# A change to a kernel

A Trainium2 kernel in Tile. Each change is traced through the code before it is run; then its result is given, and at the end why.

## The inputs

The reference program's inputs, by name, type and shape:

~~~text
x: float32 [32, 128, 56, 56]
L0_conv_dw_weight: float32 [4, 128, 128]
L0_conv_dw_bias: float32 [4, 128]
L0_conv_fc1_w: float32 [33, 128]
L0_conv_fc1_b: float32 [33]
L0_conv_fc2_w: float32 [4, 33]
L0_conv_fc2_b: float32 [4]
L0_conv_ds_weight: float32 [128, 1, 3, 3]
L0_conv_ds_bias: float32 [128]
L1_conv_coeffs: float32 [10]
L2_conv_Wq: float32 [512, 64]
L2_conv_bq: float32 [512]
L2_conv_Wk: float32 [512, 64]
L2_conv_bk: float32 [512]
L2_conv_Wv: float32 [128, 128]
L2_conv_bv: float32 [128]
L2_conv_Wp: float32 [128, 1, 3, 3]
L2_conv_bp: float32 [128]
L3_conv_norm_w: float32 [128]
L3_conv_norm_b: float32 [128]
L3_conv_in_proj_w: float32 [512, 128]
L3_conv_conv_w: float32 [256, 4]
L3_conv_conv_b: float32 [256]
L3_conv_x_proj_w: float32 [40, 256]
L3_conv_dt_proj_w: float32 [256, 8]
L3_conv_dt_proj_b: float32 [256]
L3_conv_A_log: float32 [256, 16]
L3_conv_D: float32 [256]
L3_conv_out_proj_w: float32 [128, 256]
~~~

## The kernel

This version passes the check below.

~~~python
from contextlib import ExitStack
import numpy as np
import concourse.bass as bass
import concourse.tile as tile
from concourse import mybir
from concourse.bass import ds
from concourse.masks import make_identity
from concourse._compat import with_exitstack
F32 = mybir.dt.float32
AF = mybir.ActivationFunctionType
ALU = mybir.AluOpType
AX = mybir.AxisListType
P = 128
H = W = 56
L = H * W
ROWS = 8
CH = ROWS * W
NCH = L // CH
HALO = 5
PW = W + 2 * HALO
UNROLL = 2
KEXP = 4
HID = 33
TEMP = 34.0
DILATIONS = (1, 3, 5)
NSPL = 10
NKNOT = 14
GMIN, GMAX = -2.0, 2.0
SCH = 2 * W * 7
HEADS = 8
GRID = 8
P2 = GRID * GRID
D2 = L // HEADS
ATT_EPS = 1e-7
DI = 2
NST = 16
DTR = 8
DCONV = 4
GN_EPS = 1e-5
LN_EPS = 1e-5
@with_exitstack
def tile_conv_stack(ctx: ExitStack, tc: tile.TileContext, out: bass.AP, x: bass.AP, w: dict):
    nc = tc.nc
    B = x.shape[0]
    const = ctx.enter_context(tc.tile_pool(name="const", bufs=1))
    xpool = ctx.enter_context(tc.tile_pool(name="xpool", bufs=2))
    big = ctx.enter_context(tc.tile_pool(name="big", bufs=2))
    small = ctx.enter_context(tc.tile_pool(name="small", bufs=2))
    tmp = ctx.enter_context(tc.tile_pool(name="tmp", bufs=2))
    spl = ctx.enter_context(tc.tile_pool(name="spl", bufs=2))
    attp = ctx.enter_context(tc.tile_pool(name="attp", bufs=1))
    ssm = ctx.enter_context(tc.tile_pool(name="ssm", bufs=2))
    ps_mm = ctx.enter_context(tc.tile_pool(name="ps_mm", bufs=4, space=bass.MemoryType.PSUM))
    ps_bc = ctx.enter_context(tc.tile_pool(name="ps_bc", bufs=2, space=bass.MemoryType.PSUM))
    ps_y = ctx.enter_context(tc.tile_pool(name="ps_y", bufs=1, space=bass.MemoryType.PSUM))
    def load(name, shape, src=None):
        t = const.tile(list(shape), F32, tag=name, name=name)
        nc.sync.dma_start(t[:], w[name] if src is None else src)
        return t
    gmat = load("gmat", [P, P])
    dwT = load("dwT", [P, KEXP, P])
    dwb = load("dwb", [P, KEXP])
    fc1T = load("fc1T", [P, HID])
    fc1b = load("fc1b", [HID, 1])
    fc2T = load("fc2T", [HID, KEXP])
    fc2b = load("fc2b", [P, KEXP], w["fc2b"].to_broadcast([P, KEXP]))
    dsw = load("dsw", [P, 9])
    dsb = load("dsb", [P, 1])
    wqT = load("wqT", [P2 + 1, HEADS * P2])
    wkT = load("wkT", [P2 + 1, HEADS * P2])
    wv = load("wv", [P, P])
    wp = load("wp", [P, 9])
    bp = load("bp", [P, 1])
    normw = load("normw", [P, 1])
    normb = load("normb", [P, 1])
    inT = load("inT", [P, 2 * DI * P])
    convb = load("convb", [P, DI])
    xprojT = load("xprojT", [P, DI, P])
    dtT = load("dtT", [P, DI * P])
    dtb = load("dtb", [P, DI])
    amat = load("alog", [P, DI, NST])
    dvec = load("dvec", [P, DI])
    outT = load("outT", [P, DI, P])
    ident = const.tile([P, P], F32, name="ident")
    make_identity(nc, ident[:])
    jmat = const.tile([P, P], F32, name="jmat")
    nc.vector.memset(jmat[:], 1.0 / P)
    cent = const.tile([P, P], F32, name="cent")
    nc.vector.tensor_sub(cent[:], ident[:], jmat[:])
    mhalf = const.tile([P, 1], F32, name="mhalf")
    nc.vector.memset(mhalf[:], -0.5)
    one = const.tile([P, 1], F32, name="one")
    nc.vector.memset(one[:], 1.0)
    dsdiag = const.tile([P, 9, P], F32, name="dsdiag")
    wpdiag = const.tile([P, 9, P], F32, name="wpdiag")
    for t in range(9):
        nc.vector.tensor_scalar_mul(dsdiag[:, t, :], ident[:], dsw[:, t : t + 1])
        nc.vector.tensor_scalar_mul(wpdiag[:, t, :], ident[:], wp[:, t : t + 1])
    ddiag = const.tile([P, DI, P], F32, name="ddiag")
    for db in range(DI):
        nc.vector.tensor_scalar_mul(ddiag[:, db, :], ident[:], dvec[:, db : db + 1])
    dsbh = const.tile([P, 1], F32, name="dsbh")
    nc.vector.tensor_scalar_mul(dsbh[:], dsb[:], 0.5)
    convbh = const.tile([P, DI], F32, name="convbh")
    nc.vector.tensor_scalar_mul(convbh[:], convb[:], 0.5)
    NM = NKNOT - 2
    cpad = const.tile([P, NSPL + 4], F32, name="cpad")
    nc.vector.memset(cpad[:], 0.0)
    nc.sync.dma_start(cpad[:, 2 : 2 + NSPL], w["coeffs"].to_broadcast([P, NSPL]))
    pc = const.tile([P, NM], F32, name="pc")
    nc.vector.tensor_add(pc[:], cpad[:, 0:NM], cpad[:, 2 : 2 + NM])
    nc.vector.scalar_tensor_tensor(pc[:], cpad[:, 1 : 1 + NM], -2.0, pc[:], ALU.mult, ALU.add)
    nc.vector.tensor_scalar_mul(pc[:], pc[:], 1.0 / 6.0)
    qc = cpad[:, 1 : 1 + NM]
    clast = cpad[:, 1 + NSPL : 2 + NSPL]
    negm = const.tile([P, NM], F32, name="negm")
    for m in range(NM):
        nc.vector.memset(negm[:, m : m + 1], -float(m + 1))
    bv1 = const.tile([P, 2], F32, name="bv1")
    nc.vector.memset(bv1[:], 1.0)
    nc.sync.dma_start(bv1[:, 0:1], w["bv"])
    winT = const.tile([P, DCONV, DI * P], F32, name="winT")
    nc.sync.dma_start(winT[:], w["convwT"].to_broadcast([P, DCONV * DI * P]).rearrange("p (k e) -> p k e", k=DCONV))
    for k in range(DCONV):
        nc.vector.tensor_mul(winT[:, k, :], winT[:, k, :], inT[:, 0 : DI * P])
    wzT = inT[:, DI * P :]
    nc.scalar.activation(amat[:], amat[:], AF.Exp)
    nc.vector.tensor_scalar_mul(amat[:], amat[:], -1.0)
    pad = const.tile([P, PW, PW], F32, name="pad")
    nc.vector.memset(pad[:], 0.0)
    def psum(cols=CH, rows=P):
        t = ps_mm.tile([P, 512], F32, tag="mm", name="mm")
        return t[:rows, :cols]
    def group_stats(xt):
        st = small.tile([P, NCH, 6], F32, tag="st", name="st")
        for j in range(NCH):
            nc.vector.bn_stats(st[:, j, :], xt[:, j * CH : (j + 1) * CH])
        mv = small.tile([P, 2], F32, tag="mv", name="mv")
        nc.vector.bn_aggr(mv[:], st[:].rearrange("p a b -> p (a b)"))
        pm = psum(1)
        nc.tensor.matmul(pm, gmat[:], mv[:, 0:1], start=True, stop=True)
        mg = small.tile([P, 1], F32, tag="mg", name="mg")
        nc.vector.tensor_copy(mg[:], pm)
        dm = small.tile([P, 1], F32, tag="dm", name="dm")
        nc.vector.tensor_sub(dm[:], mv[:, 0:1], mg[:])
        vv = small.tile([P, 1], F32, tag="vv", name="vv")
        nc.vector.scalar_tensor_tensor(vv[:], dm[:], dm[:, 0:1], mv[:, 1:2], ALU.mult, ALU.add)
        pv = psum(1)
        nc.tensor.matmul(pv, gmat[:], vv[:], start=True, stop=True)
        ve = small.tile([P, 1], F32, tag="ve", name="ve")
        nc.vector.tensor_scalar_add(ve[:], pv, GN_EPS)
        rs = small.tile([P, 1], F32, tag="rs", name="rs")
        nc.gpsimd.tensor_tensor(rs[:], ve[:], mhalf[:], ALU.pow)
        return mg, rs, dm
    def normalize(dst, src, mg, rs):
        nc.vector.tensor_scalar(dst, src, mg[:, 0:1], rs[:, 0:1], ALU.subtract, ALU.mult)
    def silu(dst, ps, bias_half):
        v = tmp.tile([P, CH], F32, tag="v", name="v")
        t = tmp.tile([P, CH], F32, tag="t", name="t")
        nc.scalar.activation(v[:], ps, AF.Identity, bias=bias_half, scale=0.5)
        nc.scalar.activation(t[:], ps, AF.Tanh, bias=bias_half, scale=0.5)
        nc.vector.scalar_tensor_tensor(dst, t[:], 1.0, v[:], ALU.add, ALU.mult)
    def depthwise(j, dil, diag):
        ps = psum()
        for t in range(9):
            r0 = HALO + j * ROWS + (t // 3 - 1) * dil
            c0 = HALO + (t % 3 - 1) * dil
            nc.tensor.matmul(
                ps.rearrange("p (r c) -> p r c", c=W),
                diag[:, t, :],
                pad[:, r0 : r0 + ROWS, c0 : c0 + W],
                start=(t == 0),
                stop=(t == 8),
            )
        return ps
    def dynamic_conv(xt):
        mg, rs, dm = group_stats(xt)
        pooled = small.tile([P, 1], F32, tag="pooled", name="pooled")
        nc.vector.tensor_mul(pooled[:], dm[:], rs[:])
        ph = psum(1, HID)
        nc.tensor.matmul(ph, fc1T[:], pooled[:], start=True, stop=True)
        hid = small.tile([HID, 1], F32, tag="hid", name="hid")
        nc.vector.tensor_scalar(hid[:], ph, fc1b[:, 0:1], 0.0, ALU.add, ALU.max)
        pl = psum(KEXP)
        nc.tensor.matmul(pl, hid[:].to_broadcast([HID, P]), fc2T[:], start=True, stop=True)
        att = small.tile([P, KEXP], F32, tag="att", name="att")
        nc.vector.tensor_add(att[:], pl, fc2b[:])
        mx = small.tile([P, 1], F32, tag="mx", name="mx")
        nc.vector.tensor_reduce(mx[:], att[:], AX.X, ALU.max)
        nc.vector.tensor_scalar(att[:], att[:], mx[:, 0:1], 1.0 / TEMP, ALU.subtract, ALU.mult)
        nc.scalar.activation(att[:], att[:], AF.Exp)
        nc.vector.tensor_reduce(mx[:], att[:], AX.X, ALU.add)
        nc.vector.reciprocal(mx[:], mx[:])
        nc.vector.tensor_scalar_mul(att[:], att[:], mx[:, 0:1])
        aggT = small.tile([P, P], F32, tag="aggT", name="aggT")
        nc.vector.tensor_scalar_mul(aggT[:], dwT[:, 0, :], att[:, 0:1])
        for k in range(1, KEXP):
            nc.vector.scalar_tensor_tensor(aggT[:], dwT[:, k, :], att[:, k : k + 1], aggT[:], ALU.mult, ALU.add)
        prod = small.tile([P, KEXP], F32, tag="attb", name="attb")
        nc.vector.tensor_mul(prod[:], att[:], dwb[:])
        aggb = small.tile([P, 1], F32, tag="aggb", name="aggb")
        nc.vector.tensor_reduce(aggb[:], prod[:], AX.X, ALU.add)
        for j in range(NCH):
            xn = tmp.tile([P, CH], F32, tag="xn", name="xn")
            normalize(xn[:], xt[:, j * CH : (j + 1) * CH], mg, rs)
            ps = psum()
            nc.tensor.matmul(ps, aggT[:], xn[:], start=True, stop=True)
            r0 = HALO + j * ROWS
            nc.scalar.activation(
                pad[:, r0 : r0 + ROWS, HALO : HALO + W],
                ps.rearrange("p (r c) -> p r c", c=W),
                AF.Identity,
                bias=aggb[:, 0:1],
            )
        for j in range(NCH):
            cols = slice(j * CH, (j + 1) * CH)
            for dil in DILATIONS:
                ps = depthwise(j, dil, dsdiag)
                g = tmp.tile([P, CH], F32, tag="g", name="g")
                silu(g[:], ps, dsbh[:, 0:1])
                nc.gpsimd.tensor_add(xt[:, cols], xt[:, cols], g[:])
    def spline(xt):
        mg, rs, _ = group_stats(xt)
        for j in range(L // SCH):
            xs = xt[:, j * SCH : (j + 1) * SCH]
            u = spl.tile([P, SCH], F32, tag="u", name="u")
            normalize(u[:], xs, mg, rs)
            nc.vector.tensor_scalar(u[:], u[:], GMIN, GMAX, ALU.max, ALU.min)
            wgt = spl.tile([P, SCH], F32, tag="wgt", name="wgt")
            nc.vector.tensor_scalar(wgt[:], u[:], GMAX, clast, ALU.is_ge, ALU.mult)
            nc.gpsimd.tensor_add(xs, xs, wgt[:])
            nc.vector.tensor_scalar(u[:], u[:], -GMIN, (NKNOT - 1) / (GMAX - GMIN), ALU.add, ALU.mult)
            for m in range(NM):
                hat = spl.tile([P, SCH], F32, tag="hat", name="hat")
                nc.scalar.activation(hat[:], u[:], AF.Abs, bias=negm[:, m : m + 1])
                nc.scalar.activation(hat[:], hat[:], AF.Relu, bias=one[:, 0:1], scale=-1.0)
                wgt = spl.tile([P, SCH], F32, tag="wgt", name="wgt")
                nc.scalar.activation(wgt[:], hat[:], AF.Square)
                nc.vector.tensor_scalar(wgt[:], wgt[:], pc[:, m : m + 1], qc[:, m : m + 1], ALU.mult, ALU.add)
                nc.vector.tensor_mul(wgt[:], wgt[:], hat[:])
                nc.gpsimd.tensor_add(xs, xs, wgt[:])
    def linear_attention(xt):
        mg, rs, _ = group_stats(xt)
        xn = big.tile([P, L + DCONV - 1], F32, tag="big", name="xn2")[:, :L]
        normalize(xn, xt[:], mg, rs)
        s1 = attp.tile([P, H * GRID], F32, tag="s1", name="s1")
        nc.vector.tensor_reduce(s1[:], xn.rearrange("p (a b) -> p a b", b=W // GRID), AX.X, ALU.add)
        s2 = attp.tile([P, GRID, GRID], F32, tag="s2", name="s2")
        nc.vector.tensor_reduce(
            s2[:], s1[:].rearrange("p (a r b) -> p a b r", a=GRID, b=GRID), AX.X, ALU.add
        )
        pt = psum(P, P2)
        nc.tensor.transpose(pt, s2[:].rearrange("p a b -> p (a b)"), ident[:])
        poolT = attp.tile([P2 + 1, P], F32, tag="poolT", name="poolT")
        nc.scalar.activation(poolT[:P2, :], pt, AF.Copy, scale=float(GRID * GRID) / L)
        nc.vector.memset(poolT[P2 : P2 + 1, :], 1.0)
        pk = psum(HEADS * P2)
        nc.tensor.matmul(pk, poolT[:], wkT[:], start=True, stop=True)
        k = attp.tile([P, HEADS * P2], F32, tag="k", name="k")
        nc.scalar.activation(k[:], pk, AF.Relu)
        qT = attp.tile([P2, HEADS, P], F32, tag="qT", name="qT")
        for g in range(2):
            pq = psum(4 * P, P2)
            for i in range(4):
                h = 4 * g + i
                nc.tensor.matmul(
                    pq[:, i * P : (i + 1) * P], wqT[:, h * P2 : (h + 1) * P2], poolT[:], start=True, stop=True
                )
            nc.scalar.activation(
                qT[:, 4 * g : 4 * g + 4, :].rearrange("p a b -> p (a b)"), pq, AF.Relu
            )
        pw = psum(HEADS * P2)
        nc.tensor.matmul(pw, wv[:], k[:], start=True, stop=True)
        wk = attp.tile([P, HEADS * P2], F32, tag="wk", name="wk")
        nc.vector.tensor_copy(wk[:], pw)
        pb = psum(2 * HEADS, P2)
        for h in range(HEADS):
            nc.tensor.matmul(
                pb[:, 2 * h : 2 * h + 2], k[:, h * P2 : (h + 1) * P2], bv1[:], start=True, stop=True
            )
        kb = attp.tile([P2, 2 * HEADS], F32, tag="kb", name="kb")
        nc.vector.tensor_copy(kb[:], pb)
        pd = psum(HEADS)
        for h in range(HEADS):
            nc.tensor.matmul(
                pd[:, h : h + 1], qT[:, h, :], kb[:, 2 * h + 1 : 2 * h + 2], start=True, stop=True
            )
        rden = attp.tile([P, HEADS], F32, tag="rden", name="rden")
        nc.vector.tensor_scalar_add(rden[:], pd, ATT_EPS)
        nc.vector.reciprocal(rden[:], rden[:])
        for h in range(HEADS):
            px = psum(D2, P2)
            nc.tensor.matmul(
                px, wk[:, h * P2 : (h + 1) * P2], xn[:, h * D2 : (h + 1) * D2], start=True, stop=True
            )
            kx = attp.tile([P2, D2], F32, tag="kx", name="kx", bufs=2)
            nc.scalar.activation(kx[:], px, AF.Identity, bias=kb[:, 2 * h : 2 * h + 1])
            pa = psum(D2)
            nc.tensor.matmul(pa, qT[:, h, :], kx[:], start=True, stop=True)
            r0 = HALO + h * (D2 // W)
            nc.vector.tensor_scalar_mul(
                pad[:, r0 : r0 + D2 // W, HALO : HALO + W],
                pa.rearrange("p (r c) -> p r c", c=W),
                rden[:, h : h + 1],
            )
        for j in range(NCH):
            cols = slice(j * CH, (j + 1) * CH)
            ps = depthwise(j, 1, wpdiag)
            nc.vector.scalar_tensor_tensor(xt[:, cols], ps, bp[:, 0:1], xt[:, cols], ALU.add, ALU.add)
    def mamba(xt, dst):
        mg, rs, _ = group_stats(xt)
        xn = big.tile([P, L + DCONV - 1], F32, tag="big", name="xn3")
        var = big.tile([P, L + DCONV - 1], F32, tag="big", name="var")[:, :L]
        nc.vector.memset(xn[:, : DCONV - 1], 0.0)
        xc0 = xn[:, DCONV - 1 :]
        for j in range(NCH):
            cols = slice(j * CH, (j + 1) * CH)
            xg = tmp.tile([P, CH], F32, tag="xn", name="xg")
            normalize(xg[:], xt[:, cols], mg, rs)
            pc_ = psum()
            nc.tensor.matmul(pc_, cent[:], xg[:], start=True, stop=True)
            sq = tmp.tile([P, CH], F32, tag="g", name="sq")
            nc.scalar.activation(sq[:], pc_, AF.Square)
            nc.vector.tensor_copy(xc0[:, cols], pc_)
            pv = psum()
            nc.tensor.matmul(pv, jmat[:], sq[:], start=True, stop=True)
            nc.vector.tensor_scalar_add(var[:, cols], pv, LN_EPS)
        nc.scalar.activation(var, var, AF.Ln)
        nc.scalar.activation(var, var, AF.Exp, scale=-0.5)
        nc.vector.tensor_mul(xc0, xc0, var)
        nc.vector.tensor_scalar(xc0, xc0, normw[:, 0:1], normb[:, 0:1], ALU.mult, ALU.add)
        last = small.tile([P, NST, DI], F32, tag="last", name="last")
        for j in range(NCH):
            cols = slice(j * CH, (j + 1) * CH)
            xc = ssm.tile([P, DI, CH], F32, tag="xc", name="xc")
            sz = ssm.tile([P, DI, CH], F32, tag="sz", name="sz")
            for db in range(DI):
                ch = slice(db * P, (db + 1) * P)
                ps = psum()
                for k in range(DCONV):
                    nc.tensor.matmul(
                        ps, winT[:, k, ch], xn[:, j * CH + k : j * CH + k + CH], start=(k == 0), stop=(k == DCONV - 1)
                    )
                silu(xc[:, db, :], ps, convbh[:, db : db + 1])
                ps = psum()
                nc.tensor.matmul(ps, wzT[:, ch], xc0[:, cols], start=True, stop=True)
                silu(sz[:, db, :], ps, 0.0)
            ps = psum()
            for db in range(DI):
                nc.tensor.matmul(ps, xprojT[:, db, :], xc[:, db, :], start=(db == 0), stop=(db == DI - 1))
            dbl = ssm.tile([P, CH], F32, tag="dbl", name="dbl")
            nc.scalar.copy(dbl[:], ps)
            delta = ssm.tile([P, DI, CH], F32, tag="delta", name="delta")
            du = ssm.tile([P, DI, CH], F32, tag="du", name="du")
            for db in range(DI):
                ps = psum()
                nc.tensor.matmul(ps, dtT[:, db * P : (db + 1) * P], dbl[:], start=True, stop=True)
                nc.scalar.activation(du[:, db, :], ps, AF.Abs, bias=dtb[:, db : db + 1])
                nc.vector.tensor_scalar(delta[:, db, :], ps, dtb[:, db : db + 1], 0.0, ALU.add, ALU.max)
            nc.scalar.activation(du[:], du[:], AF.Exp, scale=-1.0)
            nc.scalar.activation(du[:], du[:], AF.Ln, bias=one[:, 0:1])
            nc.vector.tensor_add(delta[:], delta[:], du[:])
            nc.vector.tensor_mul(du[:], delta[:], xc[:])
            py = [ps_y.tile([P, 512], F32, tag=f"y{db}", name=f"y{db}")[:, :CH] for db in range(DI)]
            for db in range(DI):
                nc.tensor.matmul(py[db], ddiag[:, db, :], xc[:, db, :], start=True, stop=False)
            for n in range(NST):
                pb = ps_bc.tile([P, 512], F32, tag="bc", name="pb")[:, :CH]
                nc.tensor.matmul(
                    pb, ident[:, DTR + n : DTR + n + 1].to_broadcast([P, P]), dbl[:], start=True, stop=True
                )
                pcn = ps_bc.tile([P, 512], F32, tag="bc", name="pcn")[:, :CH]
                nc.tensor.matmul(
                    pcn,
                    ident[:, DTR + NST + n : DTR + NST + n + 1].to_broadcast([P, P]),
                    dbl[:],
                    start=True,
                    stop=True,
                )
                cs = ssm.tile([P, CH], F32, tag="cs", name="cs")
                nc.scalar.copy(cs[:], pcn)
                da = ssm.tile([P, DI, CH], F32, tag="da", name="da")
                for db in range(DI):
                    nc.scalar.activation(da[:, db, :], delta[:, db, :], AF.Exp, scale=amat[:, db, n : n + 1])
                dbu = ssm.tile([P, DI, CH], F32, tag="dbu", name="dbu")
                nc.vector.tensor_mul(dbu[:], du[:], pb.unsqueeze(1).to_broadcast([P, DI, CH]))
                hs = ssm.tile([P, DI, CH], F32, tag="hs", name="hs")
                for db in range(DI):
                    nc.vector.tensor_tensor_scan(
                        hs[:, db, :],
                        da[:, db, :],
                        dbu[:, db, :],
                        0.0 if j == 0 else last[:, n, db : db + 1],
                        ALU.mult,
                        ALU.add,
                    )
                if j < NCH - 1:
                    nc.gpsimd.tensor_copy(last[:, n, :], hs[:, :, CH - 1])
                hc = ssm.tile([P, DI, CH], F32, tag="hc", name="hc")
                nc.gpsimd.tensor_mul(hc[:], hs[:], cs[:].unsqueeze(1).to_broadcast([P, DI, CH]))
                for db in range(DI):
                    nc.tensor.matmul(py[db], ident[:], hc[:, db, :], start=False, stop=(n == NST - 1))
            for db in range(DI):
                nc.vector.tensor_mul(sz[:, db, :], sz[:, db, :], py[db])
            ps = psum()
            for db in range(DI):
                nc.tensor.matmul(ps, outT[:, db, :], sz[:, db, :], start=(db == 0), stop=(db == DI - 1))
            nc.vector.tensor_add(xt[:, cols], xt[:, cols], ps)
            nc.sync.dma_start(dst[:, cols], xt[:, cols])
    xv = x.rearrange("b c l -> c b l")
    ov = out.rearrange("b c l -> c b l")
    unroll = UNROLL if B % UNROLL == 0 else 1
    with tc.For_i(0, B, unroll) as i:
        for b in range(unroll):
            xt = xpool.tile([P, L], F32, tag="x", name="x")
            nc.sync.dma_start(xt[:], xv[:, ds(i + b, 1), :].squeeze(1))
            dynamic_conv(xt)
            spline(xt)
            linear_attention(xt)
            mamba(xt, ov[:, ds(i + b, 1), :].squeeze(1))
def _layout(a):
    c = np.ascontiguousarray
    group = np.kron(np.eye(P // 4, dtype=np.float32), np.full((4, 4), 0.25, np.float32))
    def halves(v):
        return c(np.moveaxis(v.reshape((DI, P) + v.shape[1:]), 0, 1))
    def padded(v, rows, cols):
        return c(np.pad(v, ((0, rows - v.shape[0]), (0, cols - v.shape[1]))))
    def biased(v, b):
        return c(np.concatenate([v.T, b[None, :]], 0))
    return {
        "gmat": group,
        "dwT": c(a["L0_conv_dw_weight"].transpose(2, 0, 1)),
        "dwb": c(a["L0_conv_dw_bias"].T),
        "fc1T": c(a["L0_conv_fc1_w"].T),
        "fc1b": a["L0_conv_fc1_b"].reshape(HID, 1),
        "fc2T": c(a["L0_conv_fc2_w"].T),
        "fc2b": a["L0_conv_fc2_b"].reshape(1, KEXP),
        "dsw": a["L0_conv_ds_weight"].reshape(P, 9),
        "dsb": a["L0_conv_ds_bias"].reshape(P, 1),
        "coeffs": a["L1_conv_coeffs"].reshape(1, NSPL),
        "wqT": biased(a["L2_conv_Wq"], a["L2_conv_bq"]),
        "wkT": biased(a["L2_conv_Wk"], a["L2_conv_bk"]),
        "wv": a["L2_conv_Wv"],
        "bv": a["L2_conv_bv"].reshape(P, 1),
        "wp": a["L2_conv_Wp"].reshape(P, 9),
        "bp": a["L2_conv_bp"].reshape(P, 1),
        "normw": a["L3_conv_norm_w"].reshape(P, 1),
        "normb": a["L3_conv_norm_b"].reshape(P, 1),
        "inT": c(a["L3_conv_in_proj_w"].T),
        "convwT": c(a["L3_conv_conv_w"].T).reshape(1, DCONV * DI * P),
        "convb": halves(a["L3_conv_conv_b"]),
        "xprojT": halves(padded(a["L3_conv_x_proj_w"].T, DI * P, P)),
        "dtT": padded(a["L3_conv_dt_proj_w"].T, P, DI * P),
        "dtb": halves(a["L3_conv_dt_proj_b"]),
        "alog": halves(a["L3_conv_A_log"]),
        "dvec": halves(a["L3_conv_D"]),
        "outT": halves(c(a["L3_conv_out_proj_w"].T)),
    }
def kernel(**inputs):
    import concourse.bacc as bacc
    from concourse.bass_utils import run_bass_kernel_spmd
    a = {k: np.asarray(v) for k, v in inputs.items()}
    x = np.ascontiguousarray(a["x"])
    B = x.shape[0]
    arrays = {"x_dram": x.reshape(B, P, L)}
    for k, v in _layout(a).items():
        arrays[f"{k}_dram"] = v
    nc = bacc.Bacc("TRN2", target_bir_lowering=False, num_devices=1)
    aps = {
        k: nc.dram_tensor(k, v.shape, mybir.dt.from_np(v.dtype), kind="ExternalInput").ap() for k, v in arrays.items()
    }
    out = nc.dram_tensor("out_dram", (B, P, L), F32, kind="ExternalOutput").ap()
    w = {k[: -len("_dram")]: v for k, v in aps.items()}
    with tile.TileContext(nc) as tc:
        tile_conv_stack(tc, out, w.pop("x"), w)
    r = run_bass_kernel_spmd(nc, [arrays], core_ids=[0])
    return r.results[0]["out_dram"].reshape(x.shape)
~~~

## The check

Each version is built for the chip and then run in the instruction-level simulator with its race detector on. The run must end, and the outputs must be finite and agree with the reference within bounds. A version can fail by a data race, a semaphore race, a deadlock, NaN or inf, wrong values, a read of memory that it has not written, or a refusal by the build. The simulator fills memory that was never written with NaN and refuses most reads of bytes that still belong to an earlier tile. Tile gives a tile its slot at its first write; tiles of one tag take their slots in the order in which the code first writes them, while other ready work may be reordered; a deadlock over slots is found when the kernel is built.

## Change 1, to the kernel above

~~~diff
--- before.py
+++ after.py
@@ -18,7 +18,7 @@
 NCH = L // CH
 HALO = 5
 PW = W + 2 * HALO
-UNROLL = 2
+UNROLL = 4
 KEXP = 4
 HID = 33
 TEMP = 34.0
@@ -44,7 +44,7 @@
     B = x.shape[0]
     const = ctx.enter_context(tc.tile_pool(name="const", bufs=1))
     xpool = ctx.enter_context(tc.tile_pool(name="xpool", bufs=2))
-    big = ctx.enter_context(tc.tile_pool(name="big", bufs=2))
+    big = ctx.enter_context(tc.tile_pool(name="big", bufs=3))
     small = ctx.enter_context(tc.tile_pool(name="small", bufs=2))
     tmp = ctx.enter_context(tc.tile_pool(name="tmp", bufs=2))
     spl = ctx.enter_context(tc.tile_pool(name="spl", bufs=2))
@@ -212,6 +212,7 @@
                 AF.Identity,
                 bias=aggb[:, 0:1],
             )
+            yield
         for j in range(NCH):
             cols = slice(j * CH, (j + 1) * CH)
             for dil in DILATIONS:
@@ -219,11 +220,12 @@
                 g = tmp.tile([P, CH], F32, tag="g", name="g")
                 silu(g[:], ps, dsbh[:, 0:1])
                 nc.gpsimd.tensor_add(xt[:, cols], xt[:, cols], g[:])
+                yield
     def spline(xt):
         mg, rs, _ = group_stats(xt)
         for j in range(L // SCH):
             xs = xt[:, j * SCH : (j + 1) * SCH]
-            u = spl.tile([P, SCH], F32, tag="u", name="u")
+            u = spl.tile([P, SCH], F32, tag="u", name="u", bufs=1)
             normalize(u[:], xs, mg, rs)
             nc.vector.tensor_scalar(u[:], u[:], GMIN, GMAX, ALU.max, ALU.min)
             wgt = spl.tile([P, SCH], F32, tag="wgt", name="wgt")
@@ -239,15 +241,16 @@
                 nc.vector.tensor_scalar(wgt[:], wgt[:], pc[:, m : m + 1], qc[:, m : m + 1], ALU.mult, ALU.add)
                 nc.vector.tensor_mul(wgt[:], wgt[:], hat[:])
                 nc.gpsimd.tensor_add(xs, xs, wgt[:])
+                yield
     def linear_attention(xt):
         mg, rs, _ = group_stats(xt)
         xn = big.tile([P, L + DCONV - 1], F32, tag="big", name="xn2")[:, :L]
         normalize(xn, xt[:], mg, rs)
-        s1 = attp.tile([P, H * GRID], F32, tag="s1", name="s1")
-        nc.vector.tensor_reduce(s1[:], xn.rearrange("p (a b) -> p a b", b=W // GRID), AX.X, ALU.add)
+        s1 = attp.tile([P, HEADS * P2], F32, tag="k", name="s1")[:, : H * GRID]
+        nc.vector.tensor_reduce(s1, xn.rearrange("p (a b) -> p a b", b=W // GRID), AX.X, ALU.add)
         s2 = attp.tile([P, GRID, GRID], F32, tag="s2", name="s2")
         nc.vector.tensor_reduce(
-            s2[:], s1[:].rearrange("p (a r b) -> p a b r", a=GRID, b=GRID), AX.X, ALU.add
+            s2[:], s1.rearrange("p (a r b) -> p a b r", a=GRID, b=GRID), AX.X, ALU.add
         )
         pt = psum(P, P2)
         nc.tensor.transpose(pt, s2[:].rearrange("p a b -> p (a b)"), ident[:])
@@ -288,6 +291,7 @@
         rden = attp.tile([P, HEADS], F32, tag="rden", name="rden")
         nc.vector.tensor_scalar_add(rden[:], pd, ATT_EPS)
         nc.vector.reciprocal(rden[:], rden[:])
+        yield
         for h in range(HEADS):
             px = psum(D2, P2)
             nc.tensor.matmul(
@@ -303,121 +307,162 @@
                 pa.rearrange("p (r c) -> p r c", c=W),
                 rden[:, h : h + 1],
             )
+            yield
         for j in range(NCH):
             cols = slice(j * CH, (j + 1) * CH)
             ps = depthwise(j, 1, wpdiag)
             nc.vector.scalar_tensor_tensor(xt[:, cols], ps, bp[:, 0:1], xt[:, cols], ALU.add, ALU.add)
-    def mamba(xt, dst):
+            yield
+    def layer_norm(xt):
         mg, rs, _ = group_stats(xt)
         xn = big.tile([P, L + DCONV - 1], F32, tag="big", name="xn3")
         var = big.tile([P, L + DCONV - 1], F32, tag="big", name="var")[:, :L]
         nc.vector.memset(xn[:, : DCONV - 1], 0.0)
-        xc0 = xn[:, DCONV - 1 :]
+        body = xn[:, DCONV - 1 :]
         for j in range(NCH):
             cols = slice(j * CH, (j + 1) * CH)
             xg = tmp.tile([P, CH], F32, tag="xn", name="xg")
             normalize(xg[:], xt[:, cols], mg, rs)
-            pc_ = psum()
-            nc.tensor.matmul(pc_, cent[:], xg[:], start=True, stop=True)
+            pm = psum()
+            nc.tensor.matmul(pm, cent[:], xg[:], start=True, stop=True)
             sq = tmp.tile([P, CH], F32, tag="g", name="sq")
-            nc.scalar.activation(sq[:], pc_, AF.Square)
-            nc.vector.tensor_copy(xc0[:, cols], pc_)
+            nc.scalar.activation(sq[:], pm, AF.Square)
+            nc.vector.tensor_copy(body[:, cols], pm)
             pv = psum()
             nc.tensor.matmul(pv, jmat[:], sq[:], start=True, stop=True)
             nc.vector.tensor_scalar_add(var[:, cols], pv, LN_EPS)
+            yield
         nc.scalar.activation(var, var, AF.Ln)
         nc.scalar.activation(var, var, AF.Exp, scale=-0.5)
-        nc.vector.tensor_mul(xc0, xc0, var)
-        nc.vector.tensor_scalar(xc0, xc0, normw[:, 0:1], normb[:, 0:1], ALU.mult, ALU.add)
-        last = small.tile([P, NST, DI], F32, tag="last", name="last")
-        for j in range(NCH):
-            cols = slice(j * CH, (j + 1) * CH)
-            xc = ssm.tile([P, DI, CH], F32, tag="xc", name="xc")
-            sz = ssm.tile([P, DI, CH], F32, tag="sz", name="sz")
+        nc.vector.tensor_mul(body, body, var)
+        nc.vector.tensor_scalar(body, body, normw[:, 0:1], normb[:, 0:1], ALU.mult, ALU.add)
+        yield
+        return xn
+    def ssm_inputs(xn, j):
+        xc = ssm.tile([P, DI, CH], F32, tag="xc", name="xc")
+        sz = ssm.tile([P, DI, CH], F32, tag="sz", name="sz")
+        for db in range(DI):
+            ch = slice(db * P, (db + 1) * P)
+            ps = psum()
+            for k in range(DCONV):
+                nc.tensor.matmul(
+                    ps, winT[:, k, ch], xn[:, j * CH + k : j * CH + k + CH], start=(k == 0), stop=(k == DCONV - 1)
+                )
+            silu(xc[:, db, :], ps, convbh[:, db : db + 1])
+            yield
+            ps = psum()
+            c0 = j * CH + DCONV - 1
+            nc.tensor.matmul(ps, wzT[:, ch], xn[:, c0 : c0 + CH], start=True, stop=True)
+            silu(sz[:, db, :], ps, 0.0)
+            yield
+        ps = psum()
+        for db in range(DI):
+            nc.tensor.matmul(ps, xprojT[:, db, :], xc[:, db, :], start=(db == 0), stop=(db == DI - 1))
+        dbl = ssm.tile([P, CH], F32, tag="dbl", name="dbl")
+        nc.scalar.copy(dbl[:], ps)
+        yield
+        delta = ssm.tile([P, DI, CH], F32, tag="delta", name="delta")
+        du = ssm.tile([P, DI, CH], F32, tag="du", name="du")
+        for db in range(DI):
+            ps = psum()
+            nc.tensor.matmul(ps, dtT[:, db * P : (db + 1) * P], dbl[:], start=True, stop=True)
+            nc.scalar.activation(du[:, db, :], ps, AF.Abs, bias=dtb[:, db : db + 1])
+            nc.vector.tensor_scalar(delta[:, db, :], ps, dtb[:, db : db + 1], 0.0, ALU.add, ALU.max)
+            yield
+        nc.scalar.activation(du[:], du[:], AF.Exp, scale=-1.0)
+        nc.scalar.activation(du[:], du[:], AF.Ln, bias=one[:, 0:1])
+        nc.vector.tensor_add(delta[:], delta[:], du[:])
+        nc.vector.tensor_mul(du[:], delta[:], xc[:])
+        yield
+        return xc, sz, dbl, delta, du
+    def scan_chunk(xt, dst, last, j, ins, behind):
+        xc, sz, dbl, delta, du = ins
+        cols = slice(j * CH, (j + 1) * CH)
+        py = [ps_y.tile([P, 512], F32, tag=f"y{db}", name=f"y{db}")[:, :CH] for db in range(DI)]
+        for db in range(DI):
+            nc.tensor.matmul(py[db], ddiag[:, db, :], xc[:, db, :], start=True, stop=False)
+        def add_state(hs, n):
             for db in range(DI):
-                ch = slice(db * P, (db + 1) * P)
-                ps = psum()
-                for k in range(DCONV):
-                    nc.tensor.matmul(
-                        ps, winT[:, k, ch], xn[:, j * CH + k : j * CH + k + CH], start=(k == 0), stop=(k == DCONV - 1)
-                    )
-                silu(xc[:, db, :], ps, convbh[:, db : db + 1])
-                ps = psum()
-                nc.tensor.matmul(ps, wzT[:, ch], xc0[:, cols], start=True, stop=True)
-                silu(sz[:, db, :], ps, 0.0)
-            ps = psum()
+                nc.tensor.matmul(py[db], ident[:], hs[:, db, :], start=False, stop=(n == NST - 1))
+        pending = None
+        for n in range(NST):
+            rows = []
+            for r in (DTR + n, DTR + NST + n):
+                pb = ps_bc.tile([P, 512], F32, tag="bc", name="pb")[:, :CH]
+                nc.tensor.matmul(pb, ident[:, r : r + 1].to_broadcast([P, P]), dbl[:], start=True, stop=True)
+                rows.append(pb)
+            cs = ssm.tile([P, CH], F32, tag="cs", name="cs")
+            nc.scalar.copy(cs[:], rows[1])
+            da = ssm.tile([P, DI, CH], F32, tag="da", name="da")
             for db in range(DI):
-                nc.tensor.matmul(ps, xprojT[:, db, :], xc[:, db, :], start=(db == 0), stop=(db == DI - 1))
-            dbl = ssm.tile([P, CH], F32, tag="dbl", name="dbl")
-            nc.scalar.copy(dbl[:], ps)
-            delta = ssm.tile([P, DI, CH], F32, tag="delta", name="delta")
-            du = ssm.tile([P, DI, CH], F32, tag="du", name="du")
+                nc.scalar.activation(da[:, db, :], delta[:, db, :], AF.Exp, scale=amat[:, db, n : n + 1])
+            hs = ssm.tile([P, DI, CH], F32, tag="hs", name="hs", bufs=4)
+            nc.vector.tensor_mul(hs[:], du[:], rows[0].unsqueeze(1).to_broadcast([P, DI, CH]))
             for db in range(DI):
-                ps = psum()
-                nc.tensor.matmul(ps, dtT[:, db * P : (db + 1) * P], dbl[:], start=True, stop=True)
-                nc.scalar.activation(du[:, db, :], ps, AF.Abs, bias=dtb[:, db : db + 1])
-                nc.vector.tensor_scalar(delta[:, db, :], ps, dtb[:, db : db + 1], 0.0, ALU.add, ALU.max)
-            nc.scalar.activation(du[:], du[:], AF.Exp, scale=-1.0)
-            nc.scalar.activation(du[:], du[:], AF.Ln, bias=one[:, 0:1])
-            nc.vector.tensor_add(delta[:], delta[:], du[:])
-            nc.vector.tensor_mul(du[:], delta[:], xc[:])
-            py = [ps_y.tile([P, 512], F32, tag=f"y{db}", name=f"y{db}")[:, :CH] for db in range(DI)]
-            for db in range(DI):
-                nc.tensor.matmul(py[db], ddiag[:, db, :], xc[:, db, :], start=True, stop=False)
-            for n in range(NST):
-                pb = ps_bc.tile([P, 512], F32, tag="bc", name="pb")[:, :CH]
-                nc.tensor.matmul(
-                    pb, ident[:, DTR + n : DTR + n + 1].to_broadcast([P, P]), dbl[:], start=True, stop=True
+                nc.vector.tensor_tensor_scan(
+                    hs[:, db, :],
+                    da[:, db, :],
+                    hs[:, db, :],
+                    0.0 if j == 0 else last[:, n, db : db + 1],
+                    ALU.mult,
+                    ALU.add,
                 )
-                pcn = ps_bc.tile([P, 512], F32, tag="bc", name="pcn")[:, :CH]
-                nc.tensor.matmul(
-                    pcn,
-                    ident[:, DTR + NST + n : DTR + NST + n + 1].to_broadcast([P, P]),
-                    dbl[:],
-                    start=True,
-                    stop=True,
-                )
-                cs = ssm.tile([P, CH], F32, tag="cs", name="cs")
-                nc.scalar.copy(cs[:], pcn)
-                da = ssm.tile([P, DI, CH], F32, tag="da", name="da")
-                for db in range(DI):
-                    nc.scalar.activation(da[:, db, :], delta[:, db, :], AF.Exp, scale=amat[:, db, n : n + 1])
-                dbu = ssm.tile([P, DI, CH], F32, tag="dbu", name="dbu")
-                nc.vector.tensor_mul(dbu[:], du[:], pb.unsqueeze(1).to_broadcast([P, DI, CH]))
-                hs = ssm.tile([P, DI, CH], F32, tag="hs", name="hs")
-                for db in range(DI):
-                    nc.vector.tensor_tensor_scan(
-                        hs[:, db, :],
-                        da[:, db, :],
-                        dbu[:, db, :],
-                        0.0 if j == 0 else last[:, n, db : db + 1],
-                        ALU.mult,
-                        ALU.add,
-                    )
-                if j < NCH - 1:
-                    nc.gpsimd.tensor_copy(last[:, n, :], hs[:, :, CH - 1])
-                hc = ssm.tile([P, DI, CH], F32, tag="hc", name="hc")
-                nc.gpsimd.tensor_mul(hc[:], hs[:], cs[:].unsqueeze(1).to_broadcast([P, DI, CH]))
-                for db in range(DI):
-                    nc.tensor.matmul(py[db], ident[:], hc[:, db, :], start=False, stop=(n == NST - 1))
-            for db in range(DI):
-                nc.vector.tensor_mul(sz[:, db, :], sz[:, db, :], py[db])
-            ps = psum()
-            for db in range(DI):
-                nc.tensor.matmul(ps, outT[:, db, :], sz[:, db, :], start=(db == 0), stop=(db == DI - 1))
-            nc.vector.tensor_add(xt[:, cols], xt[:, cols], ps)
-            nc.sync.dma_start(dst[:, cols], xt[:, cols])
+            if j < NCH - 1:
+                nc.gpsimd.tensor_copy(last[:, n, :], hs[:, :, CH - 1])
+            nc.gpsimd.tensor_mul(hs[:], hs[:], cs[:].unsqueeze(1).to_broadcast([P, DI, CH]))
+            if pending is not None:
+                add_state(*pending)
+            pending = (hs, n)
+            behind()
+        add_state(*pending)
+        for db in range(DI):
+            nc.vector.tensor_mul(sz[:, db, :], sz[:, db, :], py[db])
+        ps = psum()
+        for db in range(DI):
+            nc.tensor.matmul(ps, outT[:, db, :], sz[:, db, :], start=(db == 0), stop=(db == DI - 1))
+        nc.vector.tensor_add(xt[:, cols], xt[:, cols], ps)
+        nc.sync.dma_start(dst[:, cols], xt[:, cols])
+    def until_scan(src):
+        xt = xpool.tile([P, L], F32, tag="x", name="x")
+        nc.sync.dma_start(xt[:], src)
+        yield from dynamic_conv(xt)
+        yield from spline(xt)
+        yield from linear_attention(xt)
+        xn = yield from layer_norm(xt)
+        ins = yield from ssm_inputs(xn, 0)
+        return xt, xn, ins
+    class Pieces:
+        def __init__(self, gen):
+            self.gen, self.result, self.done = gen, None, gen is None
+        def step(self):
+            if not self.done:
+                try:
+                    next(self.gen)
+                except StopIteration as e:
+                    self.result, self.done = e.value, True
+        def finish(self):
+            while not self.done:
+                self.step()
+            return self.result
     xv = x.rearrange("b c l -> c b l")
     ov = out.rearrange("b c l -> c b l")
-    unroll = UNROLL if B % UNROLL == 0 else 1
+    unroll = next(u for u in (UNROLL, 2, 1) if B % u == 0)
     with tc.For_i(0, B, unroll) as i:
+        def image(v, b):
+            return v[:, ds(i + b, 1), :].squeeze(1)
+        ready = Pieces(until_scan(image(xv, 0))).finish()
         for b in range(unroll):
-            xt = xpool.tile([P, L], F32, tag="x", name="x")
-            nc.sync.dma_start(xt[:], xv[:, ds(i + b, 1), :].squeeze(1))
-            dynamic_conv(xt)
-            spline(xt)
-            linear_attention(xt)
-            mamba(xt, ov[:, ds(i + b, 1), :].squeeze(1))
+            xt, xn, ins = ready
+            later = Pieces(until_scan(image(xv, b + 1)) if b + 1 < unroll else None)
+            last = small.tile([P, NST, DI], F32, tag="last", name="last")
+            for j in range(NCH):
+                following = Pieces(ssm_inputs(xn, j + 1) if j + 1 < NCH else None)
+                def behind():
+                    following.step()
+                    later.step()
+                scan_chunk(xt, image(ov, b), last, j, ins, behind)
+                ins = following.finish()
+            ready = later.finish()
 def _layout(a):
     c = np.ascontiguousarray
     group = np.kron(np.eye(P // 4, dtype=np.float32), np.full((4, 4), 0.25, np.float32))
~~~

### Trace

1. The hunks in order.
   - `UNROLL` goes from 2 to 4, and `big` from 2 to 3 slots.
   - `dynamic_conv`, `spline` and `linear_attention` gain `yield`.
   - Tag `u` drops to one slot, and `s1` moves to tag `k`, sliced to 448 columns.
   - `mamba` splits into `layer_norm`, `ssm_inputs` and `scan_chunk`.
   - `dbu` and `hc` vanish. `hs`, with 4 slots, is written by the product, scanned in place, then multiplied in place.
   - The `py` matmuls trail by one `n` (`pending`).
   - `until_scan`, `Pieces` and the new loop issue the next chunk's inputs and the next image's front part between scan trips.

2. Steps available and needed. `behind()` runs 16 times in each of 7 chunks, so 112 times per image. The `later` generator yields 7 + 21 = 28 times in `dynamic_conv`. `spline` has 3136/784 = 4 blocks of 12, so 48, reaching 76. Attention gives 1 + 8 + 7 = 16, reaching 92. `layer_norm` gives 7 + 1, reaching 100. `ssm_inputs` gives 4 + 1 + 2 + 1 = 8, reaching 108. Step 109 ends it. A `following` generator ends at its 9th step. Both `finish()` calls cover any remainder.

3. Can `big` deadlock? The first image writes `xn2` in slot 0, `xn3` in slot 1 and `var` in slot 2. The next image's `xn2` comes at step 77, when slots 0 and 2 have no later reader in code. Its `xn3` comes at step 93, in chunk 5 (steps 81 to 96), at n=12. If that tile needs slot 1, the old `xn3` must be dead. Its last reader is `ssm_inputs(xn, 6)`, whose last reads of `xn` fall within the first steps of chunk 5, and which is finished by step 89. All readers therefore precede the new write in code, whichever slot is taken. `var` then takes a slot held only by a dead tile. Later images repeat the pattern.

4. Do the two-slot input tags (`xc`, `sz`, `dbl`, `delta`, `du`) ever need a third live tile? In chunk 0 the current set plus chunk 1's make two. In chunk 3 the current set plus chunk 4's again make two, chunk 2's last reads being behind. In chunk 6 `following` is None. The next image's `ssm_inputs(xn, 0)` starts at step 101, while chunk 6 began at step 97, so there are again two. The counts from step 2 keep the third one out.

5. Values held across a yield. `mg`, `rs` and `dm` are made only by the one active `later`, because `ssm_inputs` never calls `group_stats`. `aggT`, `aggb`, `qT`, `wk`, `kb` and `rden` likewise have one user at a time. `v`, `t`, `g` and `xn` in `tmp` are consumed before each yield. `u` with one slot is rewritten only after its block's 12 hats. `last` has two slots and one live image. `xt` has two slots: the current image and the next. The load of image b+2 starts when image b+1 is scanned, after all seven stores of image b in code, so the pool's release orders it.

6. `pad` is a single buffer. Its readers in attention of image b all precede `until_scan` of image b+1 in code, and `scan_chunk` never touches it. The tracked read-before-write order covers the new activation writes, and the halo stays zero because only interior cells are written.

7. `s1` in tag `k`: 448 of 512 columns are written by the reduce and read by the reduce into `s2`. `k` is then first written after `pk`, which depends on `poolT` and so on `s2`. No read of `s1` follows, so the single slot does not block. `s1.rearrange` with 8·7·8 = 448 matches the slice.

8. The in-place scan. Vector writes all of `hs` from `du` and `rows[0]`, then each scan reads `hs[:, db, :]` as second input and writes the same addresses. Each output element depends on inputs up to its own position, and earlier positions are carried as state. The Trainium skill's Vector page puts the overlap danger in the 2-port modes for partially overlapping single-source operands; here the two ranges are identical and the op takes two tensors. Pool then copies column 447 to `last[:, n, :]` before its in-place product. Each Pool core reads its own partitions, and the dependency on `hs` is tracked. At j=0 the initial value is 0.0. At j=3 it reads `last` from j=2, before the copy replaces it. At j=6 no copy is made.

9. Accumulation. `ddiag` opens `y0` and `y1` with `start=True`. At n=0 nothing is added. At n=1 state 0 is added, and at n=15 state 14. After the loop `add_state(*pending)` adds state 15 with `stop=True`. All 16 are summed before `sz` is multiplied. Live `hs` tiles in code number at most two against four slots. Intervening matmuls go to other tiles. PSUM uses 4 + 2 + 2 = 8 banks, and `y0` and `y1` own a bank each, so no foreign start clears their bits (the Trainium skill's PSUM page makes clearing per bank and quadrant). The two `bc` tiles per n are both consumed in that n. Pool touches only SBUF.

10. Space, in bytes per partition, rounded to 32.
    - `const`: 12288 for gmat to outT large tiles, 1536 identities, 9216 + 1024 diagonals, 4096 `winT`, 17440 `pad`, 1120 small ones, giving 46720.
    - `xpool` 25088. `big` 3·12576 = 37728. `small` 2432. `tmp` 14336.
    - `spl` 3136 + 12544 = 15680.
    - `attp` 2048 + 256 + 512 + 4096 + 2048 + 64 + 32 + 3136 = 12192.
    - `ssm` 35840 + 7168 + 14336 = 57344.
    - The total is 211520. The Trainium skill's SBUF page gives 224 − 16, about 208 KiB, leaving about 1,300. The old version adds 3136 for `u`, 1792 for `s1` and 7168 for `dbu`/`hc` less the two extra `hs`, and drops 12576, giving 211040. Growth is 480, inside the room, though fixed constants of the builder are not printed.

11. Python and indices. `following` and `later` are bound before `behind` is called. Generator arguments evaluate `image(xv, b + 1)` at once with b+1 < unroll. `yield from` carries `xn` and the five tiles back. `c0 = j*448 + 3` ends at 3139 for j=6, the tile's width. `next(...)` picks a divisor of B, so no image lies outside.

12. Weighing. The riskiest new access is the next image's `xn3` write at step 93, closed by `following` ending at step 89 of the same chunk. Second is the margin of about 1,300 bytes, which the sum closes. No fault is found, so a pass is the forecast, with the remaining doubt on space.

Verdict before the run: it passes the check (chance of passing: 89 in 100).

### Result

The version passed the check.

## Why change 1 passed

A near version deadlocked:

~~~text
DeadlockException: Deadlock detected!
Tile x_5271 (needed by I-5272, InstDMACopy from kernel.py::430) is waiting for a slot of tag 'x' (without tag= or offset=, a tile's tag is its name) of pool 'xpool' (bufs=2); all of that tag's slots are held by x_1503, x_221.
Tile var_3669 (needed by I-3680, InstTensorScalarPtr from kernel.py::334) is waiting for a slot of tag 'big' of pool 'big' (bufs=2); all of that tag's slots are held by xn3_1337, xn3_3668.
Tile xg_3818 (needed by I-3819, InstTensorScalarPtr from kernel.py::157) is waiting for a slot of tag 'xn' of pool 'tmp' (bufs=2); all of that tag's slots are held by xg_3772, xg_3782.
[cut]
~~~

From that version to this one (the hunks that bear on the fault; 5 others are left out):

~~~diff
--- before.py
+++ after.py
@@ -20,5 +20,4 @@
 PW = W + 2 * HALO
 UNROLL = 4
-STEPS = 2
 KEXP = 4
 HID = 33
@@ -46,5 +45,5 @@
     const = ctx.enter_context(tc.tile_pool(name="const", bufs=1))
     xpool = ctx.enter_context(tc.tile_pool(name="xpool", bufs=2))
-    big = ctx.enter_context(tc.tile_pool(name="big", bufs=2))
+    big = ctx.enter_context(tc.tile_pool(name="big", bufs=3))
     small = ctx.enter_context(tc.tile_pool(name="small", bufs=2))
     tmp = ctx.enter_context(tc.tile_pool(name="tmp", bufs=2))
@@ -463,6 +460,5 @@
                 def behind():
                     following.step()
-                    for _ in range(STEPS):
-                        later.step()
+                    later.step()
                 scan_chunk(xt, image(ov, b), last, j, ins, behind)
                 ins = following.finish()
~~~

The easiest place to break is the next image's `layer_norm`, if it issues while the current image still needs its own `xn3`. Here `behind` calls `later.step()` once, so that `xn3` falls on call 93, in chunk 5. `ssm_inputs(xn, 6)`, the last reader of the old `xn3`, was finished by call 89. With `bufs=3`, both `xn3` tiles and `var` would also fit together.

The near version took `STEPS = 2` pieces per call and had two slots. If its generators yield as the ones here do, step 93 then fell on call 47, chunk 2, n=14, with the current image's `ssm_inputs` for chunks 4, 5 and 6 still to come. The message shows `var_3669` waiting while `xn3_1337` and `xn3_3668` hold both slots. Likely, since the message is cut, the blocked `layer_norm` pieces kept shared `psum()` slots that those remaining readers needed, so `xn3_1337` was never released. `xg_3818` waiting on tag `xn` fits this. `x_5271` waits behind the unfinished `x_221`.

The deciding rule comes from the description of the check, and the message agrees with it: tiles of one tag get slots in the code's order of first writes, so a tile must not wait for a release that depends on work queued behind it. Which of the two differences would suffice alone was not run.

On a chip. No chip run of this version is shown, and a pass in the simulator leaves that open.

The trace in hindsight. The forecast was right. Steps 2 and 3 decided it: 28, 48, 16, 8 and 8 pieces make 108, placing the new `xn3` at 93 and the end of its predecessor's readers at 89. The 211520-byte sum and its margin of about 1,300 bytes recount correctly; the pass settles the doubt about fixed builder space left in step 10, and the in-place scan of step 8 as far as the simulator goes. Step 3 could have added that `bufs=3` holds both `xn3` tiles and `var` even under an early start. No step rested on left-out lines.

To carry over. When one image's front part is issued in pieces between another's scan trips, count the pieces per call and find the trip at which each shared tag is first written. Check that the slots hold every tile whose remaining readers come later in the code.
